# A change to a kernel

A Trainium2 kernel in raw Bass. Each change is traced through the code before it is run; then its result is given, and at the end why.

## The inputs

The reference program's inputs, by name, type and shape:

~~~text
x: float32 [6250, 512]
src: int32 [100000]
dst: int32 [100000]
L0_gnn_W1: float32 [512, 256]
L0_gnn_b1: float32 [256]
L0_gnn_W2: float32 [256, 512]
L0_gnn_b2: float32 [512]
L0_mix_kqv_w: float32 [512, 1536]
L0_mix_kqv_b: float32 [1536]
L0_mix_proj_w: float32 [512, 512]
L0_mix_proj_b: float32 [512]
L0_mix_n1_g: float32 [512]
L0_mix_n1_b: float32 [512]
L0_mix_n2_g: float32 [512]
L0_mix_n2_b: float32 [512]
L0_mix_mlp_w1: float32 [512, 512]
L0_mix_mlp_b1: float32 [512]
L0_mix_mlp_w2: float32 [512, 512]
L0_mix_mlp_b2: float32 [512]
L0_mix_w: float32 [256, 512]
L0_ffn_fc1_w: float32 [256, 512]
L0_ffn_fc1_b: float32 [256]
L0_ffn_fc2_w: float32 [256, 256]
L0_ffn_fc2_b: float32 [256]
~~~

## The kernel

This version passes the check below. Parts that the changes do not touch are left out, as marked.

~~~python
from contextlib import ExitStack
import numpy as np
import concourse.bass as bass
from concourse import mybir
F32, F32R, F16, BF16, I32 = (mybir.dt.float32, mybir.dt.float32r, mybir.dt.float16, mybir.dt.bfloat16,
                              mybir.dt.int32)
ALU, ACT = mybir.AluOpType, mybir.ActivationFunctionType
N, D, E = 6250, 512, 100000
P, NT = 125, 50
STEPS = NT // 2
HID, M, HL = 256, 256, 256
KC, KH = D // 128, HID // 128
RW = HID + 1
EDGE_ROWS, EDGE_COLS = P, E // P
COLS = 1024
PAIRS = E // 256 + NT
BP = 4
BATCHES = PAIRS // BP
RING = 3 * BP
# ... lines 20 to 23 left out
WQ, WV, WQW = 0, D, 2 * D
# ... lines 25 to 44 left out
assert SORTED <= STEPS - 6
def pair_counts():
    turn, second, between = 8, [9] * STEPS, 8
    start, third, lag = turn + sum(second) + between, [], 1
    while start + sum(third) < PAIRS - NT + 2:
# ... lines 50 to 56 stand in the diff
    assert all(done(lag + u - 1) >= PAIRS - NT + 2 * u + 2 for u in range(STEPS))
    return turn, second, between, third, lag
def spread(count, parts):
# ... lines 60 to 65 stand in the diff
        self.j, self.s = u // 2, u % 2
        self.g = u + STEPS * max(0, phase - 1)
        self.n = self.g
        self.b, self.loads = self.n % 2, self.n // 2
def each_step(phase):
    return [Step(phase, u) for u in range(STEPS)]
def build_program(nc, d):
    ctx = ExitStack()
    with ctx:
        def sb(name, words, dt=F32):
            return ctx.enter_context(nc.sbuf_tensor("sb_" + name, [128, words], dt))
        def new_sem(name):
            return ctx.enter_context(nc.semaphore("s_" + name))
        events, counters = {}, []
        def sem(name):
            counters.append(new_sem(name))
            return counters[-1]
        def ev(name):
            if name not in events:
                events[name] = new_sem("ev_" + name)
            return events[name]
        ACC = sb("acc", NT * RW)
# ... lines 88 to 119 left out
        acc = ACC[:, :].rearrange("p (t f) -> p t f", f=RW)
# ... lines 121 to 123 left out
        q_raw, v_raw, folded_q = w2_raw[:, :, WQ:WQ + D], w2_raw[:, :, WV:WV + D], w2_raw[:, :, WQW:WQW + M]
        raw_a = carver(ATT)
        k_raw, kt_raw, folded_k = raw_a(KC, D), raw_a(KC, D), raw_a(KC, M)
        at_start = carver(ACC)
        w1_sq, r_norm, r_scale, r_back = at_start(KC, HID), at_start(HID), at_start(HID), at_start(HID)
        r_bits, up_bits, back_bits = (at_start(HID, dt=I32) for _ in range(3))
        at_start(3440)
        gnn1_raw = at_start(KC, HID)
# ... lines 132 to 144 left out
        mlp1_w, mlp2_w = late(KC, D), late(KC, D)
# ... lines 146 to 157 left out
        b1_bc, bv_bc, bvp_bc, mb2_bc, b2_bc, fb2_bc = (
# ... lines 159 to 191 left out
        parted_h = [v[:, D:2 * D].bitcast(F16).rearrange("p (a b) -> p a b", b=2 * HID) for v in halves]
        qpT = words(rt)[:, 0:KH * 2 * P].rearrange("p (c r) -> p c r", c=KH)
        wt = halves[0].rearrange("p (c n) -> p c n", c=KC)
        vb4, vb_k, vb_q = (words(v).rearrange("p (c n) -> p c n", c=KC) for v in (kw, kpn, kps))
        hk, kptv = x_in[:, 0].rearrange("p a (b c) -> p (a b) c", c=M), x_in[:, 1].rearrange("p a (b c) -> p (a b) c", c=M)
# ... lines 197 to 203 stand in the diff
        nms = s3_(2)
        interp, fc1_t = (z4[h].rearrange("p a (b c) -> p (a b) c", c=HL) for h in (0, 1))
        bank = [ctx.enter_context(nc.psum_tensor(f"bank{i}", [128, 512], F32)) for i in range(6)]
        BA, BB, BC, BD, BE, BF = bank
        turn_bank = ctx.enter_context(nc.psum_tensor("turn_bank", [128, COLS], F32))
        BG, BH = turn_bank[:, 0:512], turn_bank[:, 512:1024]
        def rows(t):
            return t.rearrange("(p t) f -> p t f", t=NT)
        x_d, out_d = rows(d["x"]), rows(d["out"])
        table = nc.dram_tensor("hidden_rows", [N, HID], F32).ap()
        y_d = nc.dram_tensor("y_rows", [N, D], F32).ap()
        z_d = nc.dram_tensor("z_rows", [N, D], F32).ap()
# ... lines 216 to 218 left out
        all_engines = sem("phase_end")
        pair = lambda name: [sem(name + "0"), sem(name + "1")]
        e_in, c_in, proj_in, late_in, rows_in = (sem(n) for n in (
            "edges_in", "sort_consts_in", "proj_in", "late_in", "late_rows_in"))
        gnn_in, r_in, w_in, w2_in, v_in, iota_in = (new_sem(n) for n in (
# ... lines 224 to 230 stand in the diff
        split, k_mm, w_mm, w_ok, sq, ex, nx, v_mm, kpn_ok = (sem(n) for n in (
            "x_split", "kq_products", "kqw_products", "kqw_rows", "kq_squared", "exps",
            "square_sums", "v_products", "kp_scaled"))
        (h_rows, tr, h_t, feat, feat_c, r_up, r_ok, kadd, hk_mm, qn, qt, qtc,
         y_mm, y_read, zadd, z_ok, m_mm, hits, g_mm, g_add, x_high) = (sem(n) for n in (
# ... lines 236 to 238 left out
        r_high, r_low = sem("r_high_halves"), sem("r_low_halves")
        a_tr, a_t, a_mm = sem("acc_transposed"), sem("accT"), sem("w2_products")
        y_ok = pair("y_rows")
        with_b2, x1_ok, var_ok, rs_ok, llr, ll_tr, ll_t, f1, gl, f2, dl, xu, o_ok = (sem(n) for n in (
            "z_with_b2", "x1_rows", "x1_variances", "x1_inverse_roots", "ll_rows", "ll_transposed", "llT", "fc1",
            "gelu", "fc2", "delta", "x1_scaled", "out_rows"))
        def phase_end(eng, n):
            eng.drain().then_inc(all_engines, 1)
            eng.wait_ge(all_engines, 4 * n + 1)
# ... lines 248 to 253 stand in the diff
            def load_rows(t):
                sp.dma_start(x_in[0:P, t.b], x_d[:, t.u * 2:t.u * 2 + 2, :]).then_inc(x_ld[t.b], 16)
            def load_xt(t):
                sp.dma_start(xt[:, t.b].rearrange("p a b -> p (a b)"),
# ... lines 258 to 260 left out
            sp.dma_start(src_i[0:P], d["src"].rearrange("(p j) -> p j", p=P)).then_inc(e_in, 16)
            sp.dma_start(dst_i[0:P], d["dst"].rearrange("(p j) -> p j", p=P)).then_inc(e_in, 16)
            for c in counters:
                sp.sem_inc(c, 1)
            sp.sem_inc(ev("counters_set"), 1)
# ... lines 266 to 268 left out
            for t, s in ((ident, "ident"), (iota_p, "iota_p"), (after_tile, "after_tile"), (part4, "part4")):
                sp.dma_start(t[:, :], d["c_" + s]).then_inc(c_in, 16)
            for t, s in ((fb2_bc, d["L0_ffn_fc2_b"].partition_broadcast(128)), (n2g, col(d["L0_mix_n2_g"])),
                         (n2b, col(d["L0_mix_n2_b"])), (m1b, col(d["L0_mix_mlp_b1"])), (f1b, col(d["L0_ffn_fc1_b"]))):
                sp.dma_start(t[:], s, allow_slow_non_contiguous=True).then_inc(rows_in, 16)
            table_v = rows(table)
# ... lines 275 to 281 stand in the diff
                load_xt(passes[t.n + 2])
                if t.u + 2 < STEPS:
                    sp.wait_ge(hk_mm, t.u + 2)
                    load_rows(passes[t.n + 2])
                store_r(t)
            def store_y(t):
                sp.wait_ge(y_ok[t.s], t.j + 2)
                sp.dma_start(rows(y_d)[:, t.u * 2:t.u * 2 + 2, :], y_out[0:P, t.s]).then_inc(y_st[t.s], 16)
            for t in each_step(2):
                if t.u + 2 < STEPS:
                    sp.wait_ge(v_mm, t.u + 2)
                    load_xt(passes[t.n + 2])
                store_y(t)
            sp.wait_ge(v_mm, STEPS + 1)
            for t, s in ((mlp1_w, chunks(d["L0_mix_mlp_w1"])), (mlp2_w, chunks(d["L0_mix_mlp_w2"])),
                         (gnn2_w, chunks(d["L0_gnn_W2"])), (fc2_w, chunks(d["fc2_t"]))):
                sp.dma_start(t[:], s).then_inc(late_in, 16)
            sp.wait_ge(y_st[0], 16 * 13 + 1)
            sp.wait_ge(y_st[1], 16 * 12 + 1)
            phase_end(sp, 1)
            def load_xd(j, s):
                sp.dma_start(x3[0:P, s], x_d[:, bass.ds(j * 4 + 2 * s, 2), :]).then_inc(x3_ld[s], 16)
# ... lines 304 to 310 stand in the diff
            def z_stored(t):
                sp.wait_ge(z_st[t.s], 16 * (t.j + 1) + 1)
            def late_io(v):
# ... lines 314 to 326 stand in the diff
                if a + 2 < STEPS:
                    sp.wait_ge(zadd, a + 2)
# ... lines 329 to 336 stand in the diff
                load_yd(0, s)
            for t, s in ((mb2_bc, "L0_mix_mlp_b2"), (b2_bc, "L0_gnn_b2")):
                sp.dma_start(t[:, :], d[s].partition_broadcast(128)).then_inc(rows_in, 16)
            sp.dma_start(interp, chunks(d["c_interp"])).then_inc(ev_fc, 16)
# ... lines 341 to 348 stand in the diff
            def loads(done, pairs):
                for t, s in pairs:
                    pool.dma_start(t, s, allow_slow_non_contiguous=True).then_inc(done, 16)
            loads(gnn_in, ((gnn1_raw, chunks(d["L0_gnn_W1"])),))
# ... lines 353 to 379 left out
            def low_halves(t):
                pool.wait_ge(r_high, t.u + 2)
                high, low = parted_h[t.b][0:P, :, 0:HID], parted_h[t.b][0:P, :, HID:2 * HID]
                pool.tensor_tensor(low, acc[0:P, t.u * 2:t.u * 2 + 2, 0:HID], high, ALU.subtract).then_inc(r_low, 1)
# ... lines 384 to 395 left out
            def gathers(end):
                for n in range(issued[0], min(end, PAIRS)):
                    if n == 0:
                        pool.wait_ge(w_mm, STEPS * 2 + 1)
                    if n >= RING:
                        pool.wait_ge(g_mm, n - RING + 2)
                    for h in (0, 1):
                        pool.indirect_dma_start(
                            out=ring[:, n % RING * 2 + h, 0:HID], out_offset=None, in_=table,
                            in_offset=bass.IndirectOffsetOnAxis(ap=row_of[:, n, h:h + 1], axis=0)
                            ).then_inc(gathered[n % RING], 16)
                issued[0] = max(issued[0], min(end, PAIRS))
# ... lines 408 to 417 stand in the diff
            pe.wait_ge(ev("consts"), 1)
            def mean(bk, raw, n):
                for k in range(KC):
                    mm = pe.matmul(bk[:, 0:n], mean_w[:, :], raw[:, k, 0:n], start=k == 0, stop=k == KC - 1)
                return mm
            def bias_row(row, raw):
                for k in range(KC):
# ... lines 425 to 439 stand in the diff
                    for k in range(KC):
                        pe.matmul(cols[:, c:c + 1], raw[:, k, c * 128:(c + 1) * 128], n1b[:, k:k + 1],
                                  start=k == 0, stop=k == KC - 1)
                for c in range(KC):
# ... lines 444 to 457 stand in the diff
                rhs = lambda h, c: parts[:, h, c, off:off + n].bitcast(F32R)
                for c in range(KC):
                    high, low = (v[:, t.b, c, m * P:(m + 1) * P].bitcast(F32R) for v in (xh, xl))
                    pe.matmul(bk, high, rhs(0, c), start=c == 0, stop=False)
                    pe.matmul(bk, high, rhs(1, c), start=False, stop=False)
# ... lines 463 to 482 stand in the diff
            def k_products(t, m):
# ... lines 484 to 486 left out
                product((BA, BE)[m][0:P, :], t, m, w1_parts, WK, D).then_inc(k_mm, 1)
                pe.wait_ge(w_ok, t.g * 2 + 1)
                pe.wait_ge(r_up, t.u * 2 + 1)
                product((BB, BF)[m][0:P, :], t, m, w1_parts, WR, HID + M).then_inc(w_mm, 1)
# ... lines 491 to 498 left out
            def sort_part(u):
# ... lines 500 to 504 left out
                elif u == SORTED + 2:
                    pe.wait_ge(ev("past"), 1)
                    pe.matmul(BH[:, 0:PAIRS], ones_h[0:NT, :], past[0:NT, :], start=True, stop=True).then_inc(ev("pe_tiles"), 1)
# ... lines 508 to 553 left out
            def groups(count):
                for n in range(group_at[0], group_at[0] + count):
                    if n % BP == 0:
                        pe.wait_ge(hits, n // BP + 2)
                    pe.wait_ge(gathered[n % RING], 32 * (n // RING + 1))
                    if n >= 2:
                        pe.wait_ge(g_add, n)
                    for h in (0, 1):
                        bk, one_hot, row = (BE, BH)[n % 2], hit[n // BP % 2][:, n % BP * 2 + h, :], ring_h[:, n % RING * 2 + h]
                        if h == 0:
                            pe.matmul(bk[0:P, 0:RW], one_hot, row[:, LOW_AND_ONE], start=True, stop=False)
                        mm = pe.matmul(bk[0:P, 0:HID], one_hot, row[:, HIGH], start=False, stop=False)
                        if h == 1:
                            mm = pe.matmul(bk[0:P, 0:RW], one_hot, row[:, LOW_AND_ONE], start=False, stop=True)
                    mm.then_inc(g_mm, 1)
                group_at[0] += count
            def phase2(t, last):
                banks, counts = (BC, BD), spread(SECOND[t.u], 8)
# ... lines 572 to 635 left out
            pe.wait_ge(g_add, group_at[0] + 1)
# ... lines 637 to 644 left out
            def transposes(t):
                pe.wait_ge(h_rows, t.g + 2)
                pe.wait_ge(h_t, t.g * 2 + 1)
                for bk, cs in ((BF, (0, 1)), (BG, (2, 3))):
# ... lines 649 to 652 left out
                    last.then_inc(tr, 1)
            def features(t, i):
                bk = (BA, BB)[i]
                pe.wait_ge(h_t, t.g * 2 + 3)
                pe.wait_ge(feat_c, t.g * 2 + i + 1)
                if i == 1:
                    pe.wait_ge(dl, max(1, t.u - LAG + 1))
                for c in (2 * i, 2 * i + 1):
                    for k in range(KC):
                        last = pe.matmul(bk[:, (c % 2) * 250:(c % 2) * 250 + 2 * P],
# ... lines 663 to 673 stand in the diff
                for i in range(2):
                    for k in range(i, i + 3):
                        mm = pe.matmul(BC[:, i * HL:(i + 1) * HL], interp[:, k, i * 128:(i + 1) * 128], fc1_t[:, k, :],
                                       start=k == i, stop=k == i + 2)
                mm.then_inc(ev("pe_fc1"), 1)
                pe.wait_ge(ev("a_fc1"), 1)
            def acc_transposes(t):
                pe.wait_ge(h_t, min(2 * STEPS, (t.u + LAG) * 2) + 1)
                pe.wait_ge(x1_ok, t.u + 1)
                pe.wait_ge(g_add, PAIRS - NT + 2 * t.u + 2 + 1)
                for c in range(KH):
                    for m in (0, 1):
                        mm = pe.transpose(BF[:, c * 250 + m * P:c * 250 + (m + 1) * P],
                                          acc[0:P, t.u * 2 + m, c * 128:(c + 1) * 128], ident[0:P, 0:P])
                mm.then_inc(a_tr, 1)
# ... lines 689 to 695 left out
            def ll_transposes(t):
                pe.wait_ge(llr, t.u + 2)
                pe.wait_ge(z_ok, min(STEPS, t.u + LAG) + 1)
# ... lines 699 to 701 left out
            def fc1(t):
                pe.wait_ge(ll_t, t.u + 2)
                pe.wait_ge(gl, t.u + 1)
# ... lines 705 to 709 left out
            def fc2(t):
                pe.wait_ge(gl, t.u + 2)
                pe.wait_ge(dl, t.u + 1)
                for c in (0, 1):
                    mm = pe.matmul(BB[0:P, 0:HL], gT4[:, c, :], fc2_w[:, c, :], start=c == 0, stop=c == 1)
                mm.then_inc(f2, 1)
            steps = each_step(0)
            transposes(steps[0])
# ... lines 718 to 739 stand in the diff
                    mlp2(steps[a], 0)
                groups(counts[2])
                if 0 <= b < STEPS:
                    fc2(steps[b])
                if a < STEPS:
                    mlp2(steps[a], 1)
                if a + 1 < STEPS:
# ... lines 747 to 752 stand in the diff
            act.wait_ge(ev("consts"), 1)
            def stats(t):
# ... lines 755 to 760 left out
                act.activation(nmean[0:P, bass.ds(t.u * 2, 2)], sum_x[0:P, bass.ds(t.u * 2, 2)], ACT.Copy,
                               scale=-1.0 / D).then_inc(st_mean, 1)
# ... lines 763 to 767 left out
            def copy_hT(t, dst):
                for i, bk in ((0, BF), (1, BG)):
                    act.wait_ge(tr, t.g * 2 + i + 2)
                    act.copy(dst[:, t.s, 2 * i:2 * i + 2, :].rearrange("p a b -> p (a b)"), bk[:, 0:500]).then_inc(h_t, 1)
            def exps(t, banks, used):
# ... lines 773 to 777 left out
                act.activation(nxd[0:P, :], hsq[0:P, :], ACT.Copy, scale=-0.5).then_inc(nx, 1)
# ... lines 779 to 813 left out
            def phase2(t, last):
                exps(t, (BA, BG), lambda t: act.wait_ge(qn, t.u + 1))
# ... lines 816 to 823 left out
            def norm_rows(t):
                act.wait_ge(y_ld[t.s], t.j * 16 + 17)
                act.wait_ge(tr, t.g * 2 + 1)
                for m in (0, 1):
                    last = act.activation(h3[0:P, m], y3[0:P, t.s, m], ACT.Identity,
                                          scale=s12[0:P, t.u * 2 + m:t.u * 2 + m + 1], bias=nm12[0:P, t.u * 2 + m:t.u * 2 + m + 1])
                last.then_inc(h_rows, 1)
            def gelus(t, i):
# ... lines 832 to 835 left out
                mm.then_inc(feat_c, 1)
            def copy_accT(t):
                act.wait_ge(a_tr, t.u + 2)
                act.wait_ge(a_mm, t.u + 1)
                act.copy(accT.rearrange("p a b -> p (a b)"), BF[:, 0:500]).then_inc(a_t, 1)
            def copy_llT(t):
                act.wait_ge(ll_tr, t.u + 2)
                act.wait_ge(f1, t.u + 1)
                act.copy(llT.rearrange("p a b -> p (a b)"), BC[:, 0:2 * P]).then_inc(ll_t, 1)
            def tail_gelus(t):
                act.wait_ge(f1, t.u + 2)
                act.wait_ge(f2, t.u + 1)
# ... lines 848 to 856 stand in the diff
                mm.then_inc(xu, 1)
            steps = each_step(0)
            norm_rows(steps[0])
# ... lines 860 to 866 stand in the diff
                if a < STEPS:
                    act.wait_ge(m_mm, a + 1)
                    gelus(steps[a], 0)
                if 0 <= b < STEPS:
                    copy_llT(steps[b])
                if a < STEPS:
                    gelus(steps[a], 1)
                if 0 <= b < STEPS:
                    tail_gelus(steps[b])
                    scaled_rows(steps[b])
                if a == 2:
                    act.wait_ge(ev("pe_fc1"), 1)
# ... lines 879 to 884 stand in the diff
            n_self = [0]
# ... lines 886 to 897 left out
            dve.drain().then_inc(ev("consts"), 1)
# ... lines 899 to 968 left out
            def low_parts(t):
# ... lines 970 to 976 stand in the diff
                    dve.tensor_copy(bias[:, k, :], kq_cols[:, k:k + 1].to_broadcast([128, 128]))
                for c in range(KC):
# ... lines 979 to 987 stand in the diff
                                                  op0=ALU.mult, op1=ALU.mult, accum_out=gram[:, k:k + 1])
# ... lines 989 to 991 left out
                dve.tensor_scalar(w_row[:, :], banks[2][:, 0:M], half[:, 0:1], None, ALU.add)
# ... lines 993 to 995 left out
                seq(mm)
# ... lines 997 to 1046 stand in the diff
                def start(self, t):
                    self.t, self.n = t, 0
                def __call__(self, inst):
                    self.n += 1
                    inst.then_inc(self.sem, 1)
                def wait(self):
                    dve.wait_ge(self.sem, self.t.u * self.per + self.n + 1)
# ... lines 1054 to 1061 left out
            def kqw_rows(t, m, bk, row, ready):
                dve.wait_ge(w_mm, t.g * 2 + ready + 1)
                dve.wait_ge(ex, t.g * 2 + 1)
                dve.scalar_tensor_tensor(out=kw[0:P, m], in0=bk, scalar=s12[0:P, t.u * 2 + m:t.u * 2 + m + 1],
                                         in1=row[0:P, :], op0=ALU.mult, op1=ALU.add).then_inc(w_ok, 1)
# ... lines 1067 to 1140 left out
            def add_groups(count):
                for n in range(added[0], added[0] + count):
                    if n % BP == 0:
                        _, here = nc.values_load_multi_w_load_instructions(
                            pair_off[0:1, n:n + BP], engines=[mybir.EngineType.DVE], min_val=0, max_val=(NT - 1) * RW,
                            skip_runtime_bounds_check_because="the offsets are clamped where they are written")
                        offs.update(zip(range(n, n + BP), here))
                    dve.wait_ge(g_mm, n + 2)
                    if n > 0:
                        dve.wait_ge(g_add, n + 1)
                    dst = ACC[0:P, bass.ds(offs[n], RW)]
                    dve.tensor_tensor(dst, dst, (BE, BH)[n % 2][0:P, 0:RW], ALU.add).then_inc(g_add, 1)
                    if n % BP == BP - 1 and n // BP + 2 < BATCHES:
                        one_hots(n // BP + 2)
                added[0] += count
# ... lines 1156 to 1190 left out
            dve.drain().then_inc(ev("kptv"), 1)
# ... lines 1192 to 1195 left out
            dve.drain().then_inc(ev("pmat"), 1)
            add_groups(TURN - TURN // 2)
            def phase2(t, more, last):
                counts = spread(SECOND[t.u], 8)
# ... lines 1200 to 1211 left out
                dve.wait_ge(qt, t.u + 1)
                for m in (0, 1):
# ... lines 1214 to 1224 stand in the diff
                dve.wait_ge(y_st[t.s], t.j * 16 + 1)
                for m, bk in enumerate((BC, BD)):
                    dve.wait_ge(y_mm, t.u * 2 + m + 2)
                    dve.scalar_tensor_tensor(out=y_out[0:P, t.s, m], in0=bk[0:P, :], scalar=s12[0:P, bass.ds(t.u * 2 + m, 1)],
                                             in1=bvp_bc[0:P, :], op0=ALU.mult, op1=ALU.add).then_inc(y_read, 1)
# ... lines 1230 to 1248 left out
            dve.drain().then_inc(ev("v_s3"), 1)
# ... lines 1250 to 1252 left out
            def skip_rows(t):
# ... lines 1254 to 1256 left out
                dve.tensor_tensor(z3[0:P, t.s], x3[0:P, t.s], y3[0:P, t.s], ALU.add).then_inc(zadd, 1)
                dve.wait_ge(zadd, t.u + 2)
                own3(dve.tensor_tensor(z3[0:P, t.s], z3[0:P, t.s], mb2_bc[0:P, :].unsqueeze(1).to_broadcast([P, 2, D]),
                                       ALU.add))
            def z_rows(t):
                own3.wait()
                dve.wait_ge(m_mm, t.u + 2)
                for m, bk in ((0, BC), (1, BD)):
# ... lines 1265 to 1281 stand in the diff
                mm.then_inc(x1_ok, 1)
                dve.wait_ge(x1_ok, t.u + 2)
# ... lines 1284 to 1288 left out
                    mm = dve.bn_aggr(mv4[0:P, t.s, m, :], stat6[0:P, m, :])
                own4(mm)
# ... lines 1291 to 1297 stand in the diff
                dve.tensor_scalar(up[0:P, t.s], rs[0:P, t.s], 1.0, None, ALU.add)
                own4(dve.tensor_scalar(xn4[0:P], z[0:P, 1], rs[0:P, t.s, 1:2], None, ALU.mult))
                own4.wait()
                dve.tensor_scalar(nms[0:P, t.s:t.s + 1], nm4[0:P, t.s, 0:1], nm4[0:P, t.s, 1:2], 2.0, ALU.add, ALU.mult)
# ... lines 1302 to 1306 left out
                dve.scalar_tensor_tensor(out=ll[0:P], in0=cols[:, :, 0], scalar=nms[0:P, t.s:t.s + 1], in1=cols[:, :, 1],
                                         op0=ALU.add, op1=ALU.add).then_inc(llr, 1)
                dve.wait_ge(llr, t.u + 2)
                own4(dve.scalar_tensor_tensor(out=quarter[0:P], in0=ll[0:P], scalar=-0.25, in1=fb2_bc[0:P, :],
                                              op0=ALU.mult, op1=ALU.add))
# ... lines 1312 to 1330 stand in the diff
                if 0 <= b + 1 < STEPS:
                    x1_rows(steps[b + 1])
                add_groups(counts[0] + counts[1])
                if 0 <= b < STEPS:
                    out_rows(steps[b])
# ... lines 1336 to 1383 left out
~~~

## The check

Each version is built for the chip and then run in the instruction-level simulator with its race detector on. The run must end, and the outputs must be finite and agree with the reference within bounds. A version can fail by a data race, a semaphore race, a deadlock, NaN or inf, wrong values, a read of memory that it has not written, or a refusal by the build. The simulator fills memory that was never written with NaN and refuses most reads of bytes that still belong to an earlier tile.

## Change 1, to the kernel above

~~~diff
--- before.py
+++ after.py
@@ -50,7 +50,7 @@
         third.append(min(7, PAIRS - NT + 2 - start - sum(third)))
     lag = len(third) + 1
     while start + sum(third) < PAIRS:
-        third.append(min(4, PAIRS - start - sum(third)))
+        third.append(min(7 if len(third) < STEPS else 4, PAIRS - start - sum(third)))
     third += [0] * (STEPS + lag - len(third))
     done = lambda v: start + sum(third[:v])
     assert done(len(third)) == PAIRS
@@ -60,6 +60,12 @@
     return [count * (i + 1) // parts - count * i // parts for i in range(parts)]
 TURN, SECOND, BETWEEN, THIRD, LAG = pair_counts()
 LAST = STEPS + LAG
+MORE_SLOTS = STEPS + 5 - LAG
+SLOT = [u % 3 if u < MORE_SLOTS else (3 + u - MORE_SLOTS) % 7 for u in range(STEPS)]
+USE = [SLOT[:u].count(SLOT[u]) for u in range(STEPS)]
+GATHERED = next(v for v in range(LAST) if TURN + sum(SECOND) + BETWEEN + sum(THIRD[:v]) + RING >= PAIRS)
+BY_POOL = GATHERED + 2 - LAG
+assert MORE_SLOTS >= 4 and BY_POOL > MORE_SLOTS
 class Step:
     def __init__(self, phase, u):
         self.phase, self.u = phase, u
@@ -197,7 +203,8 @@
         s3_ = carver(STEP)
         x3, y3, h3, gT3 = s3_(2, 2, D), s3_(2, 2, D), s3_(2, D), s3_(KC, 2 * P)
         z3 = x3
-        z4 = [s3_(2, D) for _ in range(3)]
+        z4 = [s3_(2, D) for _ in range(3)] + [v[:, s] for v in (x3, y3) for s in (0, 1)]
+        z_of = lambda t: z4[SLOT[t.u]]
         accT, t4, xn4 = s3_(KH, 2 * P), s3_(D), s3_(D)
         ll, llT, gT4, dlt, quarter = s3_(HL), s3_(2, P), s3_(2, P), s3_(HL), s3_(HL)
         ve, rs, up, nm4, mv4 = s3_(2, 2), s3_(2, 2), s3_(2, 2), s3_(2, 2), s3_(2, 2, 2)
@@ -224,7 +231,8 @@
             "r_weights_in", "norm_weights_in", "k_weights_in", "q_weights_in", "v_weights_in", "slot_numbers_in"))
         x_ld, xt_ld, x3_ld, y_ld = (pair(n) for n in ("x_in", "xT_in", "x3_in", "y_in"))
         r_st, y_st, z_st = (pair(n) for n in ("r_stored", "y_stored", "z_stored"))
-        z_ld, o_st = ([sem(f"{n}{k}") for k in range(3)] for n in ("z_in", "out_stored"))
+        z_ld, o_st = ([sem(f"{n}{k}") for k in range(7)] for n in ("z_in", "out_stored"))
+        pool_b2, pool_o, b2_rows = sem("z_with_b2_by_pool"), sem("out_rows_by_pool"), sem("b2_rows")
         gathered = [new_sem(f"gathered{k}") for k in range(RING)]
         st_sum, st_mean, st_sq, scaled = (sem(n) for n in ("stat_sums", "stat_means", "stat_squares", "row_scales"))
         sort_ok, sort_tr = sem("sort_exchanges"), sem("keys_transposed")
@@ -248,6 +256,14 @@
         ev_fc = sem("fc_in")
         dve_self, pool_self = sem("dve_self"), sem("pool_self")
         dve_own = [sem(f"dve_own{i}") for i in range(4)]
+        weights_products, weights_steps = new_sem("weights_products"), new_sem("weights_steps")
+        made_by_pe = ("gnn1_mean", "gnn1_norms", "r_back", "k_raw", "q_raw", "k_mean", "v_raw", "q_mean", "v_mean")
+        made_by_dve = ("bias_in", "gnn1_squares", "r_scales", "gnn1_split", "k_gained", "q_gained", "v_gained", "k_split",
+                       "qv_centred")
+        def made(name):
+            if name in made_by_pe:
+                return weights_products, made_by_pe.index(name) + 1
+            return weights_steps, made_by_dve.index(name) + 1
         block = ctx.enter_context(nc.Block())
         @block.sync
         def _(sp):
@@ -275,7 +291,7 @@
             def store_r(t):
                 sp.wait_ge(r_low, t.u + 2)
                 sp.dma_start(table_v[:, t.u * 2:t.u * 2 + 2, :], parted[t.b][0:P]).then_inc(r_st[t.b], 16)
-            sp.wait_ge(ev("q_raw"), 1)
+            sp.wait_ge(*made("q_raw"))
             sp.dma_start(proj_w, chunks(d["L0_mix_proj_w"])).then_inc(proj_in, 16)
             for t in each_step(1):
                 sp.wait_ge(w_mm, t.g * 2 + 3)
@@ -304,7 +320,18 @@
             def load_yd(j, s):
                 sp.dma_start(y3[0:P, s], rows(y_d)[:, bass.ds(j * 4 + 2 * s, 2), :]).then_inc(y_ld[s], 16)
             def load_z(u):
-                sp.dma_start(z4[u % 3][0:P], rows(z_d)[:, u * 2:u * 2 + 2, :]).then_inc(z_ld[u % 3], 16)
+                k = SLOT[u]
+                if USE[u] > 0:
+                    sp.wait_ge(o_st[k], 16 * USE[u] + 1)
+                elif k < 3:
+                    sp.wait_ge(ev("pe_fc1"), 1)
+                else:
+                    sp.wait_ge(zadd, STEPS + 1)
+                    sp.wait_ge(h_rows, STEPS + 1)
+                    z_stored(steps[STEPS - 2])
+                    z_stored(steps[STEPS - 1])
+                z_stored(steps[u])
+                sp.dma_start(z4[k][0:P], rows(z_d)[:, u * 2:u * 2 + 2, :]).then_inc(z_ld[k], 16)
             def store_z(t):
                 sp.wait_ge(z_ok, t.u + 2)
                 sp.dma_start(rows(z_d)[:, t.u * 2:t.u * 2 + 2, :], z3[0:P, t.s]).then_inc(z_st[t.s], 16)
@@ -314,13 +341,10 @@
                 a, b = v, v - LAG
                 if 0 < a <= STEPS:
                     store_z(steps[a - 1])
-                if 0 <= b + 2 < STEPS:
-                    if b + 2 >= 3:
-                        sp.wait_ge(o_st[(b + 2) % 3], 16 * ((b + 2) // 3) + 1)
-                    else:
-                        sp.wait_ge(ev("pe_fc1"), 1)
-                    z_stored(steps[b + 2])
+                if 0 <= b + 2 < MORE_SLOTS:
                     load_z(b + 2)
+                if MORE_SLOTS <= b + 4 < STEPS:
+                    load_z(b + 4)
                 if 0 < a and a + 1 < STEPS:
                     z_stored(steps[a - 1])
                     load_xd(steps[a + 1].j, steps[a + 1].s)
@@ -329,8 +353,11 @@
                     sp.wait_ge(h_rows, a + 2)
                     load_yd(steps[a + 2].j, steps[a + 2].s)
                 if 0 <= b < STEPS:
-                    sp.wait_ge(o_ok, b + 2)
-                    sp.dma_start(out_d[:, b * 2:b * 2 + 2, :], z4[b % 3][0:P]).then_inc(o_st[b % 3], 16)
+                    if b < BY_POOL:
+                        sp.wait_ge(o_ok, b + 2)
+                    else:
+                        sp.wait_ge(pool_o, b - BY_POOL + 2)
+                    sp.dma_start(out_d[:, b * 2:b * 2 + 2, :], z4[SLOT[b]][0:P]).then_inc(o_st[SLOT[b]], 16)
             steps = each_step(0)
             for s in (0, 1):
                 load_xd(0, s)
@@ -341,8 +368,8 @@
             sp.dma_start(fc1_t, chunks(d["fc1_t"])).then_inc(ev_fc, 16)
             for v in range(LAST):
                 late_io(v)
-            for k in range(3):
-                sp.wait_ge(o_st[k], 16 * len(range(k, STEPS, 3)) + 1)
+            for k in range(7):
+                sp.wait_ge(o_st[k], 16 * SLOT.count(k) + 1)
         @block.gpsimd
         def _(pool):
             blank = float(np.array((KEY_BASE + BLANK_TILE) << (SRC_BITS + 7) | 127 << DST_BITS, np.int32).view(np.float32))
@@ -408,10 +435,28 @@
             def roots(t):
                 pool.wait_ge(var_ok, t.u + 2)
                 pool.tensor_tensor(rs[0:P, t.s], ve[0:P, t.s], neg_half[0:P, :], ALU.pow).then_inc(rs_ok, 1)
+            def out_rows(t):
+                pool.wait_ge(dl, t.u + 2)
+                pool.wait_ge(xu, t.u + 2)
+                for m in (0, 1):
+                    o = z_of(t)[0:P, m].rearrange("p (c m) -> p c m", m=2)
+                    mm = pool.tensor_tensor(o, o, dlt[0:P].unsqueeze(2).to_broadcast([P, HL, 2]), ALU.add)
+                mm.then_inc(pool_o, 1)
+            def add_b2(t):
+                pool.wait_ge(z_ld[SLOT[t.u]], 16 * USE[t.u] + 17)
+                pool.wait_ge(b2_rows, t.u - BY_POOL + 2)
+                z = z_of(t)[0:P]
+                pool.tensor_tensor(z, z, h3[0:P], ALU.add).then_inc(pool_b2, 1)
+            steps = each_step(0)
             for v in range(LAST):
                 gathers(TURN + sum(SECOND) + BETWEEN + sum(THIRD[:v]) + RING)
-                if 0 <= v - LAG + 1 < STEPS:
-                    roots(each_step(0)[v - LAG + 1])
+                b = v - LAG
+                if 0 <= b + 1 < STEPS:
+                    roots(steps[b + 1])
+                if BY_POOL <= b < STEPS:
+                    out_rows(steps[b])
+                if BY_POOL <= b + 2 < STEPS:
+                    add_b2(steps[b + 2])
         @block.tensor
         def _(pe):
             pe.wait_ge(ev("counters_set"), 1)
@@ -425,15 +470,15 @@
                     mm = pe.matmul(row[:, :], vb4[:, k, :], raw[:, k, :], start=k == 0, stop=k == KC - 1)
                 return mm
             pe.wait_ge(gnn_in, 16)
-            mean(BA, gnn1_raw, HID).then_inc(ev("gnn1_mean"), 1)
-            pe.wait_ge(ev("gnn1_squares"), 1)
+            mean(BA, gnn1_raw, HID).then_inc(made("gnn1_mean")[0], 1)
+            pe.wait_ge(*made("gnn1_squares"))
             for k in range(KC):
                 mm = pe.matmul(BA[:, 0:HID], ones[:, :], w1_sq[:, k, :], start=k == 0, stop=k == KC - 1)
-            mm.then_inc(ev("gnn1_norms"), 1)
-            pe.wait_ge(ev("r_scales"), 1)
+            mm.then_inc(made("gnn1_norms")[0], 1)
+            pe.wait_ge(*made("r_scales"))
             for c in range(KH):
                 mm = pe.matmul(BB[:, c:c + 1], r_back[0:1, c * 128:(c + 1) * 128], ones[0:1, 0:1], start=True, stop=True)
-            mm.then_inc(ev("r_back"), 1)
+            mm.then_inc(made("r_back")[0], 1)
             def raw_products(name, raw, raw_t, wt, cols, row, folds):
                 bias_row(row, raw)
                 for c in range(KC):
@@ -444,14 +489,14 @@
                     for k in range(KC):
                         mm = pe.matmul(folds[c // 2][:, (c % 2) * M:(c % 2 + 1) * M], raw_t[:, k, c * 128:(c + 1) * 128],
                                        wt[:, k, :], start=k == 0, stop=k == KC - 1)
-                mm.then_inc(ev(name + "_raw"), 1)
+                mm.then_inc(made(name + "_raw")[0], 1)
             def means(name, raw, folded, bias, wt, banks):
-                pe.wait_ge(ev(name + "_gained"), 1)
+                pe.wait_ge(*made(name + "_gained"))
                 mean(banks[0], raw, D)
                 mean(banks[1], folded, M)
                 for k in range(KC):
                     mm = pe.matmul(banks[2][:, 0:M], bias[:, k, :], wt[:, k, :], start=k == 0, stop=k == KC - 1)
-                mm.then_inc(ev(name + "_mean"), 1)
+                mm.then_inc(made(name + "_mean")[0], 1)
             def next_step(t):
                 return Step(t.phase, t.u + 1)
             def product(bk, t, m, parts, off, n):
@@ -463,20 +508,20 @@
                     mm = pe.matmul(bk, low, rhs(0, c), start=False, stop=c == KC - 1)
                 return mm
             pe.wait_ge(w_in, 5 * 16)
-            pe.wait_ge(ev("bias_in"), 1)
+            pe.wait_ge(*made("bias_in"))
             raw_products("k", k_raw, kt_raw, wt, BC, BD, (BE, BF))
             pe.wait_ge(w2_in, 3 * 16)
-            pe.wait_ge(ev("gnn1_split"), 1)
+            pe.wait_ge(*made("gnn1_split"))
             raw_products("q", q_raw, qt_raw, wt, BG, BH, (BA, BB))
             means("k", k_raw, folded_k, vb_k, wt, (BE, BF, BD))
             pe.wait_ge(v_in, 3 * 16)
-            bias_row(BC, v_raw).then_inc(ev("v_raw"), 1)
+            bias_row(BC, v_raw).then_inc(made("v_raw")[0], 1)
             means("q", q_raw, folded_q, vb_q, wt, (BG, BH[:, 0:M], BH[:, M:2 * M]))
-            pe.wait_ge(ev("v_gained"), 1)
-            mean(BC, v_raw, D).then_inc(ev("v_mean"), 1)
-            pe.wait_ge(ev("k_split"), 1)
+            pe.wait_ge(*made("v_gained"))
+            mean(BC, v_raw, D).then_inc(made("v_mean")[0], 1)
+            pe.wait_ge(*made("k_split"))
             def open_sums():
-                pe.wait_ge(ev("qv_centred"), 1)
+                pe.wait_ge(*made("qv_centred"))
                 for bk in (BC, BD):
                     pe.matmul(bk[:, :], zero_row[0:1, 0:128], zero_row[0:1, :].unsqueeze(1).to_broadcast([1, 2, M]),
                               start=True, stop=False)
@@ -663,11 +708,13 @@
                                          mlp1_w[:, k, c * 128:(c + 1) * 128], hT3[:, t.s, k, :],
                                          start=k == 0, stop=k == KC - 1)
                 last.then_inc(feat, 1)
-            def mlp2(t, m):
-                for k in range(KC):
-                    mm = pe.matmul((BC, BD)[m][0:P, :], gT3[:, k, m * P:(m + 1) * P], mlp2_w[:, k, :],
-                                   start=k == 0, stop=k == KC - 1)
-                if m == 1:
+            def mlp2(t, i):
+                pe.wait_ge(feat_c, t.u * 2 + i + 2)
+                for m in (0, 1):
+                    for k in (2 * i, 2 * i + 1):
+                        mm = pe.matmul((BC, BD)[m][0:P, :], gT3[:, k, m * P:(m + 1) * P], mlp2_w[:, k, :],
+                                       start=k == 0, stop=k == KC - 1)
+                if i == 1:
                     mm.then_inc(m_mm, 1)
             def tail_weights():
                 pe.wait_ge(ev_fc, 33)
@@ -718,22 +765,23 @@
             for v in range(LAST):
                 a, b = v, v - LAG
                 counts = spread(THIRD[v], 4)
-                if 0 <= b + 1 < STEPS:
+                if 0 <= b + 1 < STEPS and a < STEPS:
                     acc_transposes(steps[b + 1])
                 if a < STEPS:
                     features(steps[a], 0)
-                groups(counts[0])
+                    groups(counts[0])
                 if 0 <= b + 1 < STEPS:
                     w2_products(steps[b + 1])
+                if a >= STEPS:
+                    groups(counts[0] + counts[1])
                 if 0 <= b < STEPS:
                     ll_transposes(steps[b])
                 if a < STEPS:
                     features(steps[a], 1)
                 if 0 <= b < STEPS:
                     fc1(steps[b])
-                groups(counts[1])
                 if a < STEPS:
-                    pe.wait_ge(feat_c, a * 2 + 3)
+                    groups(counts[1])
                     pe.wait_ge(z_ok, a + 1)
                     if a == 2:
                         tail_weights()
@@ -747,6 +795,8 @@
                     pe.wait_ge(x1_ok, max(0, b + 2) + 1)
                     transposes(steps[a + 1])
                 groups(counts[3])
+                if a + 1 >= STEPS and b + 2 < STEPS:
+                    acc_transposes(steps[b + 2])
         @block.scalar
         def _(act):
             act.wait_ge(ev("counters_set"), 1)
@@ -848,9 +898,16 @@
                 for h in (0, 1):
                     mm = act.activation(gT4[:, h, :], BD[:, h * P:(h + 1) * P], ACT.Gelu, bias=f1b[:, h:h + 1])
                 mm.then_inc(gl, 1)
+            def counted_b2(t):
+                act.wait_ge(g_add, PAIRS - NT + 2 * t.u + 2 + 1)
+                act.wait_ge(tr, STEPS * 2 + 1)
+                act.wait_ge(pool_b2, t.u - BY_POOL + 1)
+                for m in (0, 1):
+                    mm = act.activation(h3[0:P, m], b2_bc[0:P, :], ACT.Copy, scale=acc[0:P, t.u * 2 + m, HID:RW])
+                mm.then_inc(b2_rows, 1)
             def scaled_rows(t):
                 act.wait_ge(llr, t.u + 2)
-                z = z4[t.u % 3]
+                z = z_of(t)
                 for m in (0, 1):
                     mm = act.activation(z[0:P, m], z[0:P, m], ACT.Identity, scale=up[0:P, t.s, m:m + 1],
                                         bias=nm4[0:P, t.s, m:m + 1])
@@ -860,7 +917,7 @@
             copy_hT(steps[0], hT3)
             for v in range(LAST):
                 a, b = v, v - LAG
-                if 0 <= b + 1 < STEPS:
+                if 0 <= b + 1 < STEPS and a < STEPS:
                     copy_accT(steps[b + 1])
                 if a + 1 < STEPS:
                     norm_rows(steps[a + 1])
@@ -879,6 +936,10 @@
                     act.activation(fc1e.rearrange("p a b -> p (a b)"), BC[:, :], ACT.Copy, scale=0.5).then_inc(ev("a_fc1"), 1)
                 if a + 1 < STEPS:
                     copy_hT(steps[a + 1], hT3)
+                elif b + 2 < STEPS:
+                    copy_accT(steps[b + 2])
+                    if b + 2 >= BY_POOL:
+                        counted_b2(steps[b + 2])
         @block.vector
         def _(dve):
             dve.wait_ge(ev("counters_set"), 1)
@@ -970,7 +1031,7 @@
                 dve.wait_ge(x_high, t.n + 2)
                 dve.tensor_tensor(xl[:, t.b].bitcast(F32R), xt[:, t.b], xh[:, t.b], ALU.subtract).then_inc(split, 1)
             def gains(name, raw, folded, bias, row, kq_cols, cols, row_bank, folds):
-                dve.wait_ge(ev(name + "_raw"), 1)
+                dve.wait_ge(*made(name + "_raw"))
                 dve.tensor_tensor(row[:, :], row[:, :], row_bank[:, :], ALU.add)
                 seq(dve.tensor_tensor(kq_cols, kq_cols, cols[:, 0:KC], ALU.add))
                 for k in range(KC):
@@ -979,9 +1040,9 @@
                     dve.tensor_scalar(folded[:, c, :], folds[c // 2][:, (c % 2) * M:(c % 2 + 1) * M],
                                       n1g[:, c:c + 1], None, ALU.mult)
                 seq(gain(raw))
-                dve.drain().then_inc(ev(name + "_gained"), 1)
+                dve.drain().then_inc(made(name + "_gained")[0], 1)
             def centre_with_bias(name, raw, folded, row, w_row, gram, half, unused, banks):
-                dve.wait_ge(ev(name + "_mean"), 1)
+                dve.wait_ge(*made(name + "_mean"))
                 centre(raw, banks[0], D)
                 for k in range(KC):
                     mm = dve.scalar_tensor_tensor(out=unused[:, k], in0=raw[:, k, :], scalar=1.0, in1=row[:, :],
@@ -997,50 +1058,50 @@
             dve.wait_ge(r_in, 3 * 16)
             for k in range(KC):
                 dve.tensor_copy(vb4[:, k, :], n1b[:, k:k + 1].to_broadcast([128, 128]))
-            dve.drain().then_inc(ev("bias_in"), 1)
+            dve.drain().then_inc(made("bias_in")[0], 1)
             sort_stages(0, 3)
-            dve.wait_ge(ev("gnn1_mean"), 1)
+            dve.wait_ge(*made("gnn1_mean"))
             centre(gnn1_raw, BA, HID)
             seq(dve.tensor_tensor(w1_sq, gnn1_raw, gnn1_raw, ALU.mult))
-            dve.drain().then_inc(ev("gnn1_squares"), 1)
+            dve.drain().then_inc(made("gnn1_squares")[0], 1)
             seq(dve.tensor_tensor(r_norm, b1_bc[:, :], b1_bc[:, :], ALU.mult))
-            dve.wait_ge(ev("gnn1_norms"), 1)
+            dve.wait_ge(*made("gnn1_norms"))
             seq(dve.scalar_tensor_tensor(out=r_norm, in0=BA[:, 0:HID], scalar=float(D), in1=r_norm, op0=ALU.mult, op1=ALU.add))
             ts(r_bits, r_norm.bitcast(I32), 24, ALU.logical_shift_right)
             ts(up_bits, r_bits, -1.0, ALU.mult, 203.0, ALU.add)
             ts(back_bits, r_bits, 51.0, ALU.add)
             ts(r_scale.bitcast(I32), up_bits, 23, ALU.logical_shift_left)
             ts(r_back.bitcast(I32), back_bits, 23, ALU.logical_shift_left)
-            dve.drain().then_inc(ev("r_scales"), 1)
+            dve.drain().then_inc(made("r_scales")[0], 1)
             seq(dve.tensor_tensor(gnn1_raw, gnn1_raw, r_scale.unsqueeze(1).to_broadcast([128, KC, HID]), ALU.mult))
             seq(dve.tensor_tensor(b1_bc[:, :], b1_bc[:, :], r_scale, ALU.mult))
-            dve.wait_ge(ev("r_back"), 1)
+            dve.wait_ge(*made("r_back"))
             seq(dve.tensor_copy(r_down[:, :], BB[:, 0:KH]))
             split_parts(gnn1_raw, w1_parts, WR, HID)
             seq(dve.memset(acc[0:P, :, HID:RW], 1.0))
-            dve.drain().then_inc(ev("gnn1_split"), 1)
+            dve.drain().then_inc(made("gnn1_split")[0], 1)
             sort_stages(3, 8)
             gains("k", k_raw, folded_k, vb_k, bk_bc, kqb[:, 0:KC], BC, BD, (BE, BF))
             sort_stages(8, 13)
             gains("q", q_raw, folded_q, vb_q, bq_bc, kqb[:, KC:2 * KC], BG, BH, (BA, BB))
-            dve.wait_ge(ev("v_raw"), 1)
+            dve.wait_ge(*made("v_raw"))
             seq(dve.tensor_tensor(bv_bc[:, :], bv_bc[:, :], BC[:, :], ALU.add))
             dve.tensor_tensor(bvp_bc[:, :], bvp_bc[:, :], bv_bc[:, :], ALU.add)
             seq(gain(v_raw))
-            dve.drain().then_inc(ev("v_gained"), 1)
+            dve.drain().then_inc(made("v_gained")[0], 1)
             low_parts(Step(1, 0))
             w1_unused = LATE.rearrange("p (h c n) -> p h c n", h=2, c=KC)[:, 0, :, WK:WK + D]
             w2_unused = ATT[:, 0:KC * D].rearrange("p (c n) -> p c n", c=KC)
             centre_with_bias("k", k_raw, folded_k, bk_bc, bkw_bc, gram_k, half_k, w1_unused, (BE, BF, BD))
             split_parts(k_raw, w1_parts, WK, D)
             split_parts(folded_k, w1_parts, WKW, M)
-            dve.drain().then_inc(ev("k_split"), 1)
+            dve.drain().then_inc(made("k_split")[0], 1)
             sort_stages(13, PRESORT)
             def q_and_v():
                 centre_with_bias("q", q_raw, folded_q, bq_bc, bqw_bc, gram_q, half_q, w2_unused, (BG, BH[:, 0:M], BH[:, M:2 * M]))
-                dve.wait_ge(ev("v_mean"), 1)
+                dve.wait_ge(*made("v_mean"))
                 centre(v_raw, BC, D)
-                dve.drain().then_inc(ev("qv_centred"), 1)
+                dve.drain().then_inc(made("qv_centred")[0], 1)
             class Chain:
                 def __init__(self, s, per):
                     self.sem, self.per = s, per
@@ -1214,11 +1275,11 @@
                     mm = dve.tensor_scalar(kpn[0:P, m], kp[0:P, m], rden[0:P, m:m + 1], None, ALU.mult)
                 mm.then_inc(qn, 1)
                 add_groups(counts[0] + counts[1])
+                add_groups(counts[2] + counts[3] + counts[4])
                 if more:
                     split_x(Step(2, t.u + 2), v_mm, t.u + 1, own2)
                 else:
                     own2(dve.memset(quiet[0:1, last:last + 1], 0.0))
-                add_groups(counts[2] + counts[3] + counts[4])
                 if not last:
                     q_rows(next_step(t))
                 add_groups(counts[5])
@@ -1265,17 +1326,20 @@
                     mm = dve.tensor_tensor(z3[0:P, t.s, m], z3[0:P, t.s, m], bk[0:P, :], ALU.add)
                 mm.then_inc(z_ok, 1)
             def add_b2(t):
-                dve.wait_ge(z_ld[t.u % 3], t.u // 3 * 16 + 17)
+                dve.wait_ge(z_ld[SLOT[t.u]], 16 * USE[t.u] + 17)
                 dve.wait_ge(g_add, PAIRS - NT + 2 * t.u + 2 + 1)
-                z = z4[t.u % 3]
+                z = z_of(t)
                 for m in (0, 1):
                     mm = dve.scalar_tensor_tensor(out=z[0:P, m], in0=b2_bc[0:P, :], scalar=acc[0:P, t.u * 2 + m, HID:RW],
                                                   in1=z[0:P, m], op0=ALU.mult, op1=ALU.add)
                 mm.then_inc(with_b2, 1)
             def x1_rows(t):
                 own4.start(t)
-                z = z4[t.u % 3]
-                dve.wait_ge(with_b2, t.u + 2)
+                z = z_of(t)
+                if t.u < BY_POOL:
+                    dve.wait_ge(with_b2, t.u + 2)
+                else:
+                    dve.wait_ge(pool_b2, t.u - BY_POOL + 2)
                 dve.wait_ge(a_mm, t.u + 2)
                 for m in (0, 1):
                     mm = dve.tensor_tensor(z[0:P, m], z[0:P, m], (BF, BG)[m][0:P, :], ALU.add)
@@ -1291,7 +1355,7 @@
                 own4.wait()
                 dve.tensor_scalar(ve[0:P, t.s], mv4[0:P, t.s, :, 1], EPS1, None, ALU.add).then_inc(var_ok, 1)
             def ll_rows(t):
-                z = z4[t.u % 3]
+                z = z_of(t)
                 dve.wait_ge(rs_ok, t.u + 2)
                 own4(dve.scalar_tensor_tensor(out=nm4[0:P, t.s], in0=mv4[0:P, t.s, :, 0], scalar=-1.0, in1=rs[0:P, t.s],
                                               op0=ALU.mult, op1=ALU.mult))
@@ -1312,19 +1376,23 @@
                 own4.wait()
             def out_rows(t):
                 dve.wait_ge(f2, t.u + 2)
+                if t.u > BY_POOL:
+                    dve.wait_ge(pool_o, t.u - BY_POOL + 1)
                 dve.scalar_tensor_tensor(out=dlt[0:P], in0=BB[0:P, 0:HL], scalar=0.5, in1=quarter[0:P],
                                          op0=ALU.mult, op1=ALU.add).then_inc(dl, 1)
+                if t.u >= BY_POOL:
+                    return
                 dve.wait_ge(dl, t.u + 2)
                 dve.wait_ge(xu, t.u + 2)
                 for m in (0, 1):
-                    o = z4[t.u % 3][0:P, m].rearrange("p (c m) -> p c m", m=2)
+                    o = z_of(t)[0:P, m].rearrange("p (c m) -> p c m", m=2)
                     mm = dve.tensor_tensor(o, o, dlt[0:P].unsqueeze(2).to_broadcast([P, HL, 2]), ALU.add)
                 mm.then_inc(o_ok, 1)
             steps = each_step(0)
             for v in range(LAST):
                 a, b = v, v - LAG
                 counts = spread(THIRD[v], 4)
-                if 0 <= b + 1 < STEPS:
+                if 0 <= b + 1 < min(STEPS, BY_POOL):
                     add_b2(steps[b + 1])
                 if a < STEPS:
                     skip_rows(steps[a])
~~~

### Trace

1. The diff, hunk by hunk.
 - `third` gets up to 7 groups per trip while shorter than STEPS.
 - New constants `MORE_SLOTS`, `SLOT`, `USE`, `GATHERED`, `BY_POOL`.
 - `z4` gains four views of x3 and y3; `z_ld` and `o_st` go from 3 to 7 semaphores; new `pool_b2`, `pool_o`, `b2_rows`.
 - Set-up events become two counting semaphores through `made(...)`; SP, PE and DVE use them.
 - SP `load_z`, `late_io`, the output stores and the final waits follow `SLOT`.
 - Pool gains `out_rows` and `add_b2`.
 - PE `mlp2(t, i)` is split by k halves instead of by bank; `acc_transposes` and `groups` move in the tail.
 - ACT gains `counted_b2`, and `copy_accT` moves.
 - DVE phase 2 moves `add_groups`; phase 3 skips b2 and the output add for late steps.

2. Constants. PAIRS = 390 + 50 = 440 and start = 8 + 225 + 8 = 241. The first loop needs 151 groups: 21 sevens and a 4, so 22 entries and LAG = 23. The remaining 48 become 7, 7, 7 (entries 22 to 24), then six 4s and a 3, for 32 entries. LAST = 48. The printed assertion asks done(22 + u) >= 392 + 2u: u=0 gives 392, u=3 gives 413 >= 398, u=24 gives 440 >= 440. MORE_SLOTS = 7. SLOT is 0,1,2,0,1,2,0, then 3,4,5,6,0,1,2 and so on. GATHERED needs sum(third[:v]) >= 187; v=28 gives 184 and v=29 gives 188, so it is 29 and BY_POOL = 8. Both new assertions hold.

3. Do the counting semaphores match issue order? PE increments in the order gnn1_mean, gnn1_norms, r_back, k_raw, q_raw, k_mean, v_raw, q_mean, v_mean, which is 1 to 9 of `made_by_pe`. DVE drains give bias_in, gnn1_squares, r_scales, gnn1_split, k_gained, q_gained, v_gained, k_split, qv_centred, again 1 to 9. Each semaphore has one incrementing engine, and the TensorE page of the Trainium skill has matmuls completing in program order. Whether a left-out line still waits on an old event name cannot be seen. Semaphore use moves by +13 and -18, so there is no shortage.

4. Can SP load z into x3 or y3 too soon? Step 7 is the first, slot 3, at b=3, v=26. `sp.wait_ge(zadd, STEPS + 1)` is 26, all 25 skip adds, so the y3 and x3 reads there are over. `h_rows` at 26 covers ACT's read of y3 by `norm_rows`. `z_stored(steps[23])` asks z_st[1] >= 193 and `z_stored(steps[24])` asks z_st[0] >= 209, so z3 has been read out to DRAM; the store of step 24 was issued at v=25. No cycle and no overlap here.

5. Slot reuse. Step 5 (slot 2, USE 1) waits o_st[2] >= 17, issued at b=2, v=25, before v=26. Step 11 (slot 0, USE 3) waits o_st[0] >= 49; the store of step 6 goes out at v=29 and the load at v=30. Step 24 (slot 6, USE 2) waits 33, from steps 10 and 17. Consumers wait 16*USE + 17, one load in flight per semaphore.

6. Pool and ACT b2 chain. ACT at v=29 runs `counted_b2(steps[8])`, with pool_b2 >= 1 met by the initial 1, and b2_rows becomes 2. Pool `add_b2(8)` at v=29 waits b2_rows >= 2 and z_ld. DVE `x1_rows(8)` waits pool_b2 >= 2. For u=9, ACT waits pool_b2 >= 2, so h3 is not overwritten early, and `tr >= 51` covers PE's last transposes of h3. All Pool operands are SBUF.

7. Pool output. Pool `out_rows(8)` at v=31 waits dl >= 10 and xu >= 10. DVE writes `dlt` for u=9 only after pool_o >= 2. SP stores b=8 after pool_o >= 2. Step 7's DVE reads of `dlt` are on DVE ahead of Pool's. This closes by the quoted waits.

8. Moved tail transposes. At the end of v=24, `acc_transposes(steps[3])` waits g_add >= 399, and 241 + 172 = 413 groups have been issued by then; x1_ok >= 4 comes from `x1_rows(steps[2])` in v=24. ACT runs `copy_accT(steps[3])` at its own end of v=24. w2_products(3) follows in v=25. Orders agree on both engines.

9. Now `mlp2`. Before, mlp2(t, 0) wrote BC only and mlp2(t, 1) wrote BD only, the latter after `fc2(steps[b])`. Now i=0 does `for m in (0, 1): for k in (2 * i, 2 * i + 1)`, so the first call writes both BC and BD, with start at k=0. Who else uses BD while a < 25 and b >= 0? ACT's `tail_gelus` reads `BD[:, h * P:(h + 1) * P]` after `f1`, so `fc1` puts its result in BD (its matmul lines are left out, the read is printed).

10. Trip v=23: a=23, b=0. PE order: features(23,0), groups, w2_products(1), ll_transposes(0), features(23,1), fc1(0) into BD, groups(counts[1]), `pe.wait_ge(z_ok, 24)`, mlp2(23,0), groups, fc2(0), mlp2(23,1). The wait for the gelus having read BD is in fc2: `pe.wait_ge(gl, t.u + 2)`, that is gl >= 2. It stands after mlp2(23,0).

11. Does another wait imply it? mlp2(23,0) waits `feat_c >= 48`, incremented by gelus(23,0). ACT's order is gelus(a,0), copy_llT(b), gelus(a,1), tail_gelus(b), so feat_c = 48 comes two calls before the read of BD. Even the old feat_c wait, 49, would come before it. z_ok >= 24 is z_rows of step 22, in the previous trip. The groups wait on hits, gathered and g_add; DVE's adds at v=23 precede `out_rows(0)`, and no printed DVE wait names gl. fc1's own `gl >= t.u + 1` is the previous step.

12. BC, by contrast, stays safe: copy_llT reads BC and fc1 waits `ll_t >= t.u + 2` first. For BD nothing orders the `start=True` matmul of m=1 after ACT's read. It overlaps the same 125 partitions and columns 0:250. The PSUM page of the Trainium skill treats a TensorE write beside a ScalarE read in one bank and quadrant as a collision, and the gelus could also take mlp2 numbers. Trip v=24 (b=1) repeats it. For v < 23 no tail read exists, so the first two dozen trips hide it.

13. DVE phase 2: the `add_groups` move crosses `split_x`, not `q_rows`; both keep their own waits. Nothing printed there conflicts.

14. Weighing: no printed build refusal or wait cycle was found. The one fault is the unordered PE write of BD against ACT's `tail_gelus` read at v=23, present on every schedule as a missing order, and a race detector should meet it before any value comparison. The forecast is a data race.

Verdict before the run: it fails with a data race (chance of passing: 5 in 100).

### Result

The version failed with a data race.

~~~text
PsumBankConflict: PSUM bank conflict (core 0): Activation READ(bank3) and the earlier PE WRITE(bank3) both use PSUM bank 3, partitions 0-31, and nothing orders them: the earlier instruction is PE instruction #6129 and engine Activation is only synchronized with PE instructions through #6117.
Prior Instruction I-12084 :  PE Matmult out=[dt.float32@bank3_set:[[512, 125], [1, 512]]] in=[dt.float32@sb_weights_set+13312:[[20992, 128], [1, 512]], dt.float32@sb_step_set+5495:[[12736, 128], [1, 125]]] start_tensor_calc=False stop_tensor_calc=False tile_size=(128, 128) tile_position=(0, 0) 
Current Instruction I-14575 : ACT Activation wait:S[s_fc2]>=1 out=[dt.float32@sb_step_set+11232:[[12736, 128], [1, 125]]] in=[dt.float32@bank3_set:[[512, 128], [1, 125]], dt.float32@sb_const_set+3920:[[6600, 128], [1, 1]], 1, 0] func=ActivationFunctionType.Gelu 
~~~

## Trying a fix

Steps 9 to 12 found it: bank3 is `BD`, PE #6129 is an `m == 1` product of `mlp2(steps[23], 0)`, and I-14575 is a gelu of `tail_gelus(steps[0])`. The `gl >= b + 2` wait must precede `mlp2(steps[a], 0)`; placed there it keeps the split by halves.

~~~diff
--- before.py
+++ after.py
@@ -784,4 +784,6 @@
                     groups(counts[1])
                     pe.wait_ge(z_ok, a + 1)
+                    if b >= 0:
+                        pe.wait_ge(gl, b + 2)
                     if a == 2:
                         tail_weights()
~~~

The new wait orders every `BD` write of trips 23 and 24 after both tail gelus. Before `tail_gelus(b)` ACT needs only `features`, `ll_transposes`, `fc1` and the previous trip's `mlp2` and `fc2`, all issued earlier on PE, so no cycle closes. The count `b + 2` is the one `fc2` uses. `BC` keeps its order. The remaining risk is a second fault in the seven slots or the Pool tail, which this stop hid. A pass is likely. Chance of passing: 80 in 100.

The patched version passed the check.

The run confirms that the wait supplies the order that the check found missing; the patched version was not run on a chip. The patch cures the fault. "every `BD` write" is false: `fc1` writes `BD` before the gelus, likely, its lines being left out. "ACT needs only" is false: `copy_accT` also waits `a_tr` and `a_mm`. The `BC` products of the first half wait too; a wait before the `m == 1` products would spare them, so "must precede `mlp2(steps[a], 0)`" asks for more than the fault needs.

## Why change 1 failed

The deciding rule is the check's: two engines may use the same partition quadrant of one PSUM bank only where waits order them, directly or through a chain. In the kernel before the change the first `mlp2` call wrote only `BC`, and the `BD` products followed `fc2` with its `pe.wait_ge(gl, t.u + 2)`. The Trainium skill's page on PSUM makes the rule real on a chip: TensorE writing and ScalarE reading one bank and quadrant at once collide, and even without a collision the gelu could read `mlp2` sums (not run).

The trace in hindsight. The forecast of a data race was right, and by the real cause. Steps 10 to 12 decided it. In step 12, "the first two dozen trips hide it" miscounts: v=0 to 22 are 23 trips. The `start=True` product that step 12 names is unordered as well, but the message names a product with `start_tensor_calc=False`. Step 9 rested in part on the left-out `fc1` matmuls, and step 11's placing of `z_rows` of step 22 on lines not printed. Step 11's "DVE's adds at v=23 precede `out_rows(0)`" is too broad: the printed code shows only `add_groups(counts[0] + counts[1])` there, which covers the groups that PE issues in that trip before `mlp2(23,0)`, so the conclusion stands. No second fault was named, and the patched version's pass agrees with that as far as the check reaches.

To carry over. When an accumulation over two PSUM banks is re-split so that its first half touches both, find each bank's other users and check that the wait releasing each bank stands before the first write to that bank, not only before the second half.
